# A change to a kernel

A Trainium2 kernel in raw Bass. Each change is traced through the code before it is run; then its result is given, and at the end why.

## The inputs

The reference program's inputs, by name, type and shape:

~~~text
x: float32 [16, 128, 128]
ctx_1024: float32 [16, 128, 128]
fside_Bx16xSxS2_0: float32 [16, 16, 128, 128]
L0_xattn_Wq: float32 [128, 128]
L0_xattn_bq: float32 [128]
L0_xattn_Wk: float32 [128, 128]
L0_xattn_bk: float32 [128]
L0_xattn_Wv: float32 [128, 128]
L0_xattn_bv: float32 [128]
L0_xattn_Wo: float32 [128, 128]
L0_xattn_bo: float32 [128]
L0_ffn_ln1_g: float32 [128]
L0_ffn_ln1_b: float32 [128]
L0_ffn_ln2_g: float32 [128]
L0_ffn_ln2_b: float32 [128]
L0_ffn_wq: float32 [128, 128]
L0_ffn_bq: float32 [128]
L0_ffn_wk: float32 [128, 128]
L0_ffn_bk: float32 [128]
L0_ffn_wv: float32 [128, 128]
L0_ffn_bv: float32 [128]
L0_ffn_wo: float32 [128, 128]
L0_ffn_bo: float32 [128]
L0_ffn_gate_w: float32 [128, 8]
L0_ffn_gate_b: float32 [8]
L0_ffn_w1: float32 [8, 128, 512]
L0_ffn_b1: float32 [8, 512]
L0_ffn_w2: float32 [8, 512, 128]
L0_ffn_b2: float32 [8, 128]
~~~

## The kernel

This version passes the check below. Parts that the changes do not touch are left out, as marked.

~~~python
import numpy as np
from contextlib import ExitStack
import concourse.bass as bass
from concourse import mybir
B, S, D = 16, 128, 128
NH, HD = 16, 8
E, F = 8, 512
FC = F // 128
EPS = 1e-5
SCALE = HD ** -0.5
G = 4
NG = NH // G
PAIR = 2 * S
NPAIR = B // 2
UNROLL = 4
NT = 3
ROWS = NT * NT * HD
KROWS = 96
VC = 32
MASKED = -1e30
TR = D // HD
TQ = S // TR
TILE = 128
NTILES = B * S // TILE + E - 1
TBUF = 4
WIDTH = 2 * D + 1
SELF, CROSS, FFN = 0, 1, 2
PERM_M = NG + 1
def wait(eng, sem, value, apart=None):
    if not isinstance(value, int) or value > 0:
        eng.wait_ge(sem, value)
        if apart is not None and not isinstance(value, int):
            eng.sem_inc(apart, 1)
class Step:
    def __init__(self, eng, layer, t):
        fixed = isinstance(t, int)
        snap = (lambda v: v) if fixed else eng.snap
        self.layer, self.t = layer, t
        self.first = snap(t * UNROLL)
        self.groups = snap(t * (UNROLL * NG))
        self.maxes = snap(t * (UNROLL * PERM_M))
    def batch(self, k):
        return self.first + (B * self.layer + k)
    def group(self, k, g):
        return self.groups + (B * NG * self.layer + k * NG + g)
    def maxuse(self, k, g):
        return self.maxes + (B * PERM_M * (self.layer - 1) + k * PERM_M + g)
    def pair(self, j):
        return self.t * 2 + (NPAIR * self.layer + j)
    def turn(self, j):
        return self.t + (NPAIR // 2 * self.layer + j // 2)
def build(nc, a, out):
    f32, bf16, i32 = mybir.dt.float32, mybir.dt.bfloat16, mybir.dt.int32
    ALU, ACT, AX = mybir.AluOpType, mybir.ActivationFunctionType, mybir.AxisListType
    ctx = ExitStack()
    with ctx:
        def sb(name, shape, dt=f32):
            return ctx.enter_context(nc.sbuf_tensor(name, shape, dt))
        def sem(name):
            return ctx.enter_context(nc.semaphore(name))
# ... lines 61 to 111 left out
        before = sb("before", [128, 128])
# ... lines 113 to 129 left out
        pb = ctx.enter_context(nc.psum_tensor("prep_bank", [128, 512], f32))
        fb = ctx.enter_context(nc.psum_tensor("finish_bank", [128, 512], f32))
        sbk = [ctx.enter_context(nc.psum_tensor(f"score_bank{i}", [128, G * S], f32)) for i in range(2)]
        mbk = [ctx.enter_context(nc.psum_tensor(f"max_bank{i}", [128, G * S], f32)) for i in range(2)]
        obk = [ctx.enter_context(nc.psum_tensor(f"out_bank{i}", [128, NG * S], f32)) for i in range(2)]
        scratch = nc.dram_tensor("parts_scratch", (2, 2, NT, HD, NH, PAIR), bf16, kind="Internal").ap()
        row_elems = NH * PAIR
        routed = nc.dram_tensor("routed_rows", (NTILES * TILE, WIDTH), f32, kind="Internal").ap()
        WRITES, READS = 2 * 16, (NT + 1) * 16
# ... lines 139 to 159 left out
        s_qk = sem("qk_ready")
        s_hi = sem("high_parts")
        s_r1 = sem("first_rest")
        s_mid = sem("middle_parts")
        s_lo = sem("low_parts")
        s_resbias = sem("residual_biased")
# ... lines 166 to 174 left out
        s_oevac = sem("out_copied")
        s_otr = sem("out_transposed")
        s_inv = sem("rowsum_inverted")
        s_invsel = sem("inverse_in_block")
# ... lines 179 to 205 left out
        P_CREDIT, PV_CREDIT, OEV_CREDIT, OTR_CREDIT, RES_CREDIT, MFREE_CREDIT = 2, 4, 2, 2, 1, 2
        SUM_CREDIT, COPY_CREDIT, HN2_CREDIT, MIDT_CREDIT, DN_CREDIT = 2, 2, 1, 1, 1
        block = ctx.enter_context(nc.Block())
        def steps(eng, layer, slot):
            def body(t, last):
                st = Step(eng, layer, t)
                for k in range(UNROLL):
                    slot(st, k, last)
            with eng.Fori(0, B // UNROLL - 1) as t:
                body(t, False)
            body(B // UNROLL - 1, True)
        def tile_slots(eng, slot):
            slot(0, 0)
            with eng.Fori(0, (NTILES - 3) // TBUF) as t:
                for k in range(1, TBUF + 1):
                    slot(eng.snap(t * TBUF + k), k)
            for s in range(NTILES - 2, NTILES + 1):
                slot(s, s)
        def due(s, k, ahead):
            return 0 <= s + ahead < NTILES if isinstance(s, int) else True
        @block.sync
        def _(sp):
# ... lines 228 to 239 left out
            sp.dma_start(gate_b[:], a["gate_b"].partition_broadcast(128)).then_inc(s_w, 16)
            def write_parts(layer, turn, i, pair_no):
                wait(sp, s_lo, pair_no + 1)
                wait(sp, s_stack[i], turn * READS)
                for w in range(1 if layer == SELF else 2):
                    sp.dma_start(scratch[i, w].rearrange("p d h k -> (d h) p k"),
                                 parts[:, i, :, w, :]).then_inc(s_wr[i], 16)
                if layer == SELF:
                    sp.sem_inc(s_wr[i], WRITES // 2)
            def read_stack(layer, turn, i, pair_no):
                wait(sp, s_wr[i], turn * WRITES + WRITES)
                wait(sp, s_e, pair_no * (2 * NG) - 2 * (2 * NG) + 2 * NG)
                wk = 0 if layer == SELF else 1
                for part in range(NT):
                    q_src = bass.AP(tensor=scratch.tensor, offset=scratch[i, 0, part].offset,
                                    ap=[[0, NT], [row_elems, HD], [1, row_elems]])
                    r0 = part * NT * HD
                    sp.dma_start(stack[r0:r0 + NT * HD, i, 0, :, :], q_src).then_inc(s_stack[i], 16)
                k_src = bass.AP(tensor=scratch.tensor, offset=scratch[i, wk].offset,
                                ap=[[0, NT], [row_elems, NT * HD], [1, row_elems]])
                sp.dma_start(stack[0:ROWS, i, 1, :, :], k_src).then_inc(s_stack[i], 16)
            def load_bias(n, batch_no, i, turn):
                wait(sp, s_e, (batch_no - 3) * NG)
                src = a["bias"][bass.ds(n, 1)].rearrange("o h q k -> q (o h) k")
                for half in range(2):
                    heads = slice(half * NH // 2, (half + 1) * NH // 2)
                    sp.dma_start(bias_in[:, i, heads, :], src[:, heads, :]).then_inc(s_bias[i], 16)
            def load_ctx(first, i, pair_no):
                wait(sp, s_t, pair_no - 1)
                sp.dma_start(ctx_in[:, i, :, :],
                             a["ctx"][bass.ds(first, 2)].rearrange("b s d -> s b d")).then_inc(s_ctx[i], 16)
            sp.wait_ge(s_dve_const, 1)
            for layer in (SELF, CROSS, FFN):
                z = Step(sp, layer, 0)
                if layer == CROSS:
# ... lines 275 to 278 left out
                if layer == SELF:
# ... lines 280 to 284 left out
                    sp.dma_start(routed.rearrange("(t p) w -> p t w", p=TILE),
                                 filler[:].unsqueeze(1).to_broadcast([128, NTILES, WIDTH])).then_inc(s_fill, 16)
                write_parts(layer, z.turn(0), 0, z.pair(0))
                read_stack(layer, z.turn(0), 0, z.pair(0))
                write_parts(layer, z.turn(1), 1, z.pair(1))
                def slot(st, k, last):
                    j = k // 2
                    if layer == CROSS and k % 2 == 0 and not last:
                        load_ctx(st.first + 2 * (j + 2), j, st.pair(j + 2))
                    if k % 2 == 0 and not (last and j == 1):
                        read_stack(layer, st.turn(j + 1), (j + 1) % 2, st.pair(j + 1))
                    if layer == CROSS and not (last and k >= 1):
                        load_bias(st.first + (k + 3), st.batch(k + 3), (k + 3) % 4, 0)
                    if k % 2 == 1 and not last:
                        write_parts(layer, st.turn(j + 2), j, st.pair(j + 2))
                steps(sp, layer, slot)
            sp.wait_ge(s_routed, 16 * B)
            def load_values(i, buf):
                wait(sp, s_xT, i + (1 - TBUF))
                sp.dma_start(tile_xn[:, buf, :], routed[bass.ds(i * TILE, TILE), 0:D]).then_inc(s_values[buf], 16)
            def load_residuals(i, buf):
                wait(sp, s_stored[buf], (i - buf) * (16 // TBUF))
                sp.dma_start(tile_res[:, buf, :], routed[bass.ds(i * TILE, TILE), D:WIDTH]).then_inc(s_residuals[buf], 16)
# ... lines 308 to 323 left out
        def _(pool):
# ... lines 325 to 357 left out
            def inverse_deviation(norm_no):
                wait(pool, s_mv, norm_no * 2 + 2, s_apart_pool)
                nc.gpsimd.tensor_scalar(vareps[:], meanvar[:, :, 1], EPS, None, ALU.add).then_inc(s_ve, 1)
                wait(pool, s_ve, norm_no + 1)
                nc.gpsimd.tensor_tensor(rstd[:], vareps[:], minus_half[:], ALU.pow).then_inc(s_rstd, 1)
            def norm_no(st, j):
                return st.pair(j) if st.layer < FFN else (st.t * 4 + (2 * NPAIR + 2 * j))
            def start_pair(st, j):
                inverse_deviation(norm_no(st, j))
                if st.layer == FFN:
                    inverse_deviation(norm_no(st, j) + 1)
                if st.layer != SELF:
                    wait(pool, s_xn, st.pair(j) * 2 + 2)
                    res = x_sb if st.layer == CROSS else y_sb
                    row = rows[:, 1 if st.layer == CROSS else 3, :]
                    for s in range(2):
                        r = res[:, st.first + (2 * j + s), :]
                        last = nc.gpsimd.tensor_tensor(r, r, row, ALU.add)
                    last.then_inc(s_resbias, 1)
            def low_parts(st, j):
                i = j % 2
                n = 1 if st.layer == SELF else 2
                wait(pool, s_mid, st.pair(j) + 1)
                nc.gpsimd.tensor_tensor(parts[:, i, 2, 0:n, :], rest[:, 0:n, :], parts[:, i, 1, 0:n, :],
                                        ALU.subtract).then_inc(s_lo, 1)
            def self_values(st, j):
                wait(pool, s_xn, st.pair(j) * 2 + 2)
                for s in range(2):
                    wait(pool, s_pv, (st.pair(j) * 2 - 2) * NG + PV_CREDIT, s_apart_pool)
                    nc.gpsimd.tensor_copy(vaug[:, (2 * j + s) % UNROLL, :, 0:HD],
                                          xn[:, j % 2, s, :].rearrange("p (d h) -> p h d", d=HD)).then_inc(s_v, 1)
            pool.wait_ge(s_dve_const, 2)
            for layer in (SELF, CROSS, FFN):
                z = Step(pool, layer, 0)
                start_pair(z, 0)
# ... lines 393 to 397 left out
                def slot(st, k, last):
                    j = k // 2
                    if k % 2 == 0 and not last:
                        start_pair(st, j + 2)
                    if k % 2 == 1:
                        if layer == SELF and not (last and j == 1):
                            self_values(st, j + 1)
                        if not last:
                            low_parts(st, j + 2)
                steps(pool, layer, slot)
# ... lines 408 to 422 left out
            def store_tile(i, buf):
                wait(pool, s_sum, i + (1 + SUM_CREDIT), s_apart_pool)
                nc.gpsimd.indirect_dma_start(
                    out=out.rearrange("b s d -> (b s) d"),
                    out_offset=bass.IndirectOffsetOnAxis(ap=tile_res[:, buf, :].bitcast(i32)[:, D:D + 1], axis=0),
                    in_=tile_res[:, buf, 0:D], in_offset=None,
                    bounds_check=B * S - 1, oob_is_err=False).then_inc(s_stored[buf], 16)
# ... lines 430 to 435 left out
        def _(pe):
            def mm(o, lhsT, rhs, start=True, stop=True, **kw):
                return nc.tensor.matmul(o, lhsT, rhs, start=start, stop=stop, **kw)
            def tr(o, src, stop=True):
                return nc.tensor.matmul(o, src, ident[:], start=True, stop=stop, is_transpose=True)
            def transposes(st, j):
                i = j % 2
                wait(pe, s_xn, st.pair(j) * 2 + 2)
                if st.layer == SELF:
                    wait(pe, s_r1, st.pair(j))
                elif st.layer == CROSS:
                    wait(pe, s_ctx[i], st.t * 16 + (j // 2 * 16 + 16))
                for s in range(2):
                    last = tr(pb[:, s * S:(s + 1) * S], xn[:, i, s, :])
                if st.layer == CROSS:
                    for s in range(2):
                        last = tr(pb[:, PAIR + s * S:PAIR + (s + 1) * S], ctx_in[:, i, s, :])
                last.then_inc(s_t, 1)
            def qk_products(st, j):
                i, key_side = j % 2, 1 if st.layer == CROSS else 0
                wq, wk = ("xq", "xk") if st.layer == CROSS else ("fq", "fk")
                wait(pe, s_hT, st.pair(j) + 1 - NPAIR)
                mm(pb[:, 0:PAIR], wx[wq][:], hT[:, i, 0, :])
                mm(pb[:, PAIR:2 * PAIR], wx[wk][:], hT[:, i, key_side, :]).then_inc(s_qkp, 1)
            def v_products(st, j):
                i, key_side = j % 2, 1 if st.layer == CROSS else 0
                wv = wx["xv" if st.layer == CROSS else "fv"]
                for s in range(2):
                    last = mm(pb[:, s * S:(s + 1) * S], hT[:, i, key_side, s * S:(s + 1) * S], wv[:])
                last.then_inc(s_vp, 1)
            def score_maxes(st, k, g):
                wait(pe, s_mfree, st.maxuse(k, g) + (1 - 2 + MFREE_CREDIT))
                if g == 0:
                    wait(pe, s_stack[k // 2 % 2], st.turn(k // 2) * READS + READS)
                i, s, bank = k // 2 % 2, k % 2, mbk[(k * PERM_M + g) % 2]
                for h in range(G):
                    last = mm(bank[:, h * S:(h + 1) * S],
                              stack[:, i, 0, g * G + h, s * S:(s + 1) * S], stack[:, i, 1, g * G + h, s * S:(s + 1) * S])
                last.then_inc(s_mp, 1)
            def max_transposed(st, k):
                wait(pe, s_mparts, st.batch(k) + (1 - B))
                wait(pe, s_mfree, st.maxuse(k, NG) + (1 - 2 + MFREE_CREDIT))
                bank = mbk[(k * PERM_M + NG) % 2]
                nc.tensor.transpose(bank[:].bitcast(bf16)[:, 0:128], maxparts[:], identb[:]).then_inc(s_mp, 1)
            def scores(st, k, g):
                i, s, bank = k // 2 % 2, k % 2, sbk[g % 2]
                wait(pe, s_p, st.group(k, g) + (1 - 2 + P_CREDIT))
                if g == 0:
                    wait(pe, s_stack[i], st.turn(k // 2) * READS + READS)
                    if st.layer == CROSS:
                        wait(pe, s_bias[k % 4], st.t * 32 + 32)
                    if st.layer != SELF:
                        wait(pe, s_mfree, st.maxuse(k, NG) + (1 + MFREE_CREDIT))
                for h in range(G):
                    o, head = bank[:, h * S:(h + 1) * S], g * G + h
                    q = stack[:, i, 0, head, s * S:(s + 1) * S]
                    key = stack[:, i, 1, head, s * S:(s + 1) * S]
                    if st.layer == SELF:
                        mm(o, identb[:], causal[:], stop=False)
                    elif st.layer == CROSS:
                        tr(o, bias_in[:, k % 4, head, :], stop=False)
                    last = mm(o, key, q, start=st.layer == FFN, stop=st.layer == SELF)
                    if st.layer != SELF:
                        last = mm(o, pick[:, head, :], maxT[:, k % 2, :], start=False)
                last.then_inc(s_e, 1)
            def add_outputs(st, k, g):
                wait(pe, s_p, st.group(k, g) + (1 + P_CREDIT))
                if g == 0:
                    wait(pe, s_v, st.batch(k) + (2 - k % 2))
                    wait(pe, s_oevac, st.batch(k) + (1 - 2 + OEV_CREDIT))
                for h in range(G):
                    last = mm(obk[k % 2][VC * h:VC * (h + 1), g * S:(g + 1) * S], vaug[:, k, g * G + h, :],
                              probs[:, g, h * S:(h + 1) * S], tile_position=(0, VC * h))
                last.then_inc(s_pv, 1)
            def out_transposed(st, k):
                wait(pe, s_oevac, st.batch(k) + (1 + OEV_CREDIT))
                wait(pe, s_res, st.batch(k) + (1 - 1 + RES_CREDIT))
                for g in range(NG):
                    last = tr(fb[:, g * S:(g + 1) * S], outT[:, k % 2, g * S:(g + 1) * S])
                last.then_inc(s_otr, 1)
            def attention_transposed(st, k):
                wait(pe, s_att, st.batch(k) + 1)
                tr(fb[:, 0:S], att[:]).then_inc(s_atr, 1)
            def out_projected(st, k):
                if st.layer == CROSS:
                    wait(pe, s_att, st.batch(k) + 1)
                    for d in range(HD):
                        last = mm(fb[:, 0:D], att_sel[:, d, :, :].rearrange("p h t -> p (h t)"), wxo[:, d, :],
                                  start=d == 0, stop=d == HD - 1)
                    last.then_inc(s_oproj, 1)
                else:
                    wait(pe, s_attT, st.batch(k) + (1 - 2 * B))
                    mm(fb[:, 0:D], attT[:], wx["fo"][:]).then_inc(s_oproj, 1)
            pe.sem_inc(s_pv, PV_CREDIT)
            pe.sem_inc(s_otr, OTR_CREDIT)
            pe.sem_inc(s_dn, DN_CREDIT)
            pe.wait_ge(s_pool_const, 12)
            pe.wait_ge(s_dve_const, 4)
            pe.wait_ge(s_w, 16 * 15)
            for layer in (SELF, CROSS, FFN):
                z = Step(pe, layer, 0)
                full = layer != SELF
                for j in range(2):
                    if layer == CROSS and j == 0:
                        pe.wait_ge(s_r1, NPAIR)
                    if layer == FFN and j == 0:
                        pe.wait_ge(s_v, 2 * B)
                    if full and j == 1:
                        wait(pe, s_v, z.batch(2))
                    transposes(z, j)
                    if full:
                        qk_products(z, j)
                        wait(pe, s_qk, z.pair(j) + 1 - NPAIR)
                    if full and j == 0:
                        v_products(z, 0)
                if full:
                    for g in range(NG):
                        score_maxes(z, 0, g)
                    max_transposed(z, 0)
                for g in range(NG // 2):
                    scores(z, 0, g)
                    if full:
                        score_maxes(z, 1, g)
                if full:
                    score_maxes(z, 1, 2)
                def slot(st, k, last):
                    j = k // 2
                    more = not (last and k >= UNROLL - 1)
                    more2 = not (last and k >= UNROLL - 2)
                    next_pair = k % 2 == 1 and not (last and j == 1)
                    pair_after = k % 2 == 0 and not last
                    add_outputs(st, k, 0)
                    if full and more:
                        score_maxes(st, k + 1, 3)
                    scores(st, k, 2)
                    add_outputs(st, k, 1)
                    scores(st, k, 3)
                    if full and more:
                        max_transposed(st, k + 1)
                    add_outputs(st, k, 2)
                    if more:
                        scores(st, k + 1, 0)
                    add_outputs(st, k, 3)
                    if pair_after:
                        if full:
                            wait(pe, s_v, st.batch(2 * (j + 1)))
                        transposes(st, j + 2)
                    if full and more2:
                        score_maxes(st, k + 2, 0)
                    out_transposed(st, k)
                    if more:
                        scores(st, k + 1, 1)
                    if full and more2:
                        score_maxes(st, k + 2, 1)
                    if full and pair_after:
                        qk_products(st, j + 2)
                    if full and next_pair:
                        wait(pe, s_qk, st.pair(j + (1 if last else 2)) + (1 - NPAIR))
                        v_products(st, j + 1)
                    if layer == FFN:
                        attention_transposed(st, k)
                    if full and more2:
                        score_maxes(st, k + 2, 2)
                    if full:
                        out_projected(st, k)
                steps(pe, layer, slot)
            pe.wait_ge(s_v, 3 * B)
            pe.wait_ge(s_res, 3 * B + RES_CREDIT)
            with pe.Fori(0, NPAIR // 2) as t:
                for i in range(2):
                    pe.wait_ge(s_xn, t * 4 + (3 * B + 2 + 2 * i))
                    pe.wait_ge(s_hn2, t * 2 + (i + HN2_CREDIT))
                    for s in range(2):
                        last = tr(pb[:, s * S:(s + 1) * S], xn[:, i, s, :])
                    last.then_inc(s_t, 1)
            pe.wait_ge(s_hn2, NPAIR + HN2_CREDIT)
            for n in range(B):
                last = mm(fb[:, n * E:(n + 1) * E], hn2T[:, n * S:(n + 1) * S], gate_w[:])
            last.then_inc(s_g, 1)
            pe.wait_ge(s_onehot, 1)
            mm(fb[:, 0:B * E], before[:], onehot[:].rearrange("p b e -> p (b e)"))
            mm(fb[:, B * E:2 * B * E], ones[:], onehot[:].rearrange("p b e -> p (b e)")).then_inc(s_rank, 1)
            def expert(i):
                return pe.value_load(tile_expert_i[0:1, i:i + 1] if isinstance(i, int)
                                     else tile_expert_i[0:1, bass.ds(i, 1)], min_val=0, max_val=E - 1)
            def tile_transposed(i, k):
                wait(pe, s_values[k % TBUF], (i - k % TBUF) * (16 // TBUF) + 16)
                wait(pe, s_tT, i - 1)
                tr((pb, fb)[k % 2][:, 0:S], tile_xn[:, k % TBUF, :]).then_inc(s_xT, 1)
            def hidden(i, k):
                e = expert(i)
                wait(pe, s_tT, i + 1)
                wait(pe, s_mid2, i - 1)
                mm(sbk[k % 2][:], hn2T_tile[:, k % 2, :], w1[:, bass.ds(e, 1), :].rearrange("p o f -> p (o f)")).then_inc(s_up, 1)
            def hidden_transposed(i, k):
                wait(pe, s_mid2, i + 1)
                wait(pe, s_midT, i + (1 - 2 + MIDT_CREDIT))
                for c in range(FC):
                    last = tr(mbk[k % 2][:, c * S:(c + 1) * S], mid[:, k % 2, c * 128:(c + 1) * 128])
                last.then_inc(s_midp, 1)
            def expert_output(i, k):
                e = expert(i)
                wait(pe, s_midT, i + (1 + MIDT_CREDIT))
                wait(pe, s_moe_out, i + (1 - 2 + SUM_CREDIT))
                for c in range(FC):
                    last = mm(obk[k % 2][:, 0:D], midT[:, k % 2, c * S:(c + 1) * S],
                              w2[:, bass.ds(e, 1), c, :].rearrange("p o d -> p (o d)"), start=c == 0, stop=c == FC - 1)
                last.then_inc(s_dn, 1)
            pe.wait_ge(s_moe, 64)
            pe.wait_ge(s_route, 1)
            tile_transposed(0, 0)
            tile_transposed(1, 1)
            hidden(0, 0)
            def expert_slot(s, k):
                if due(s, k, 1):
                    hidden(s + 1, k + 1)
                if due(s, k, 0):
                    hidden_transposed(s, k)
                if due(s, k, 2):
                    tile_transposed(s + 2, k + 2)
                if due(s, k, -1):
                    expert_output(s - 1, k - 1)
            tile_slots(pe, expert_slot)
        @block.scalar
        def _(act):
            def take_hT(st, j):
                i = j % 2
                wait(act, s_t, st.pair(j) + 1)
                wait(act, s_vp, st.pair(j) - NPAIR - 1)
                if st.layer == CROSS:
                    nc.scalar.copy(hT[:, i, :, :].rearrange("p a k -> p (a k)"), pb[:]).then_inc(s_hT, 1)
                else:
                    nc.scalar.activation(hT[:, i, 0, :], pb[:, 0:PAIR], ACT.Identity,
                                         bias=cols[:, 5:6], scale=cols[:, 4:5]).then_inc(s_hT, 1)
            def take_qk(st, j):
                wait(act, s_qkp, st.pair(j) + 1 - NPAIR)
                wait(act, s_r1, st.pair(j))
                if st.layer == CROSS:
                    nc.scalar.activation(qk[:, 0, :], pb[:, 0:PAIR], ACT.Identity, bias=xbq_scaled[:], scale=SCALE)
                    nc.scalar.activation(qk[:, 1, :], pb[:, PAIR:2 * PAIR], ACT.Identity,
                                         bias=cols[:, 1:2], scale=1.0).then_inc(s_qk, 1)
                else:
                    nc.scalar.activation(qk[:, 0, :], pb[:, 0:PAIR], ACT.Identity, bias=cols[:, 2:3], scale=1.0)
                    nc.scalar.activation(qk[:, 1, :], pb[:, PAIR:2 * PAIR], ACT.Identity,
                                         bias=cols[:, 3:4], scale=1.0).then_inc(s_qk, 1)
            def high_parts(st, j, writes):
                i = j % 2
                wait(act, s_wr[i], writes)
                if st.layer == SELF:
                    wait(act, s_t, st.pair(j) + 1)
                    nc.scalar.copy(parts[:, i, 0, 0, :], pb[:, 0:PAIR]).then_inc(s_hi, 1)
                else:
                    wait(act, s_qk, st.pair(j) + 1 - NPAIR)
                    nc.scalar.copy(parts[:, i, 0, :, :], qk[:]).then_inc(s_hi, 1)
            def middle_parts(st, j):
                i, n = j % 2, 1 if st.layer == SELF else 2
                wait(act, s_r1, st.pair(j) + 1)
                nc.scalar.copy(parts[:, i, 1, 0:n, :], rest[:, 0:n, :]).then_inc(s_mid, 1)
            def exponentials(st, k, g):
                wait(act, s_e, st.group(k, g) + 1)
                wait(act, s_pv, st.group(k, g) + (1 - 4 + PV_CREDIT))
                nc.scalar.activation(probs[:, g, :], sbk[g % 2][:], ACT.Exp,
                                     scale=1.0 if st.layer == CROSS else SCALE).then_inc(s_p, 1)
            def take_out(st, k):
                wait(act, s_pv, st.group(k, NG) + PV_CREDIT)
                wait(act, s_otr, st.batch(k) + (1 - 2 + OTR_CREDIT))
                nc.scalar.copy(outT[:, k % 2, :], obk[k % 2][:]).then_inc(s_oevac, 1)
            def take_attT(st, k):
                wait(act, s_atr, st.batch(k) + (1 - 2 * B))
                nc.scalar.copy(attT[:], fb[:, 0:S]).then_inc(s_attT, 1)
            act.sem_inc(s_p, P_CREDIT)
            act.sem_inc(s_oevac, OEV_CREDIT)
            act.sem_inc(s_copied, COPY_CREDIT)
            act.sem_inc(s_hn2, HN2_CREDIT)
            act.sem_inc(s_midT, MIDT_CREDIT)
            act.wait_ge(s_dve_const, 5)
            for layer in (SELF, CROSS, FFN):
                z = Step(act, layer, 0)
                full = layer != SELF
                for j in range(2):
                    if full:
                        take_hT(z, j)
                        take_qk(z, j)
                    high_parts(z, j, z.turn(j) * WRITES)
                    middle_parts(z, j)
                for g in range(NG // 2):
                    exponentials(z, 0, g)
                def slot(st, k, last):
                    j = k // 2
                    more = not (last and k >= UNROLL - 1)
                    pair_after = k % 2 == 0 and not last
                    parts_due = k % 2 == 1 and not last
                    exponentials(st, k, 2)
                    if parts_due and full:
                        take_qk(st, j + 2)
                    exponentials(st, k, 3)
                    if parts_due and full:
                        high_parts(st, j + 2, st.turn(j + 2) * WRITES)
                    if pair_after and not full:
                        high_parts(st, j + 2, st.turn(j + 2) * WRITES)
                    if more:
                        exponentials(st, k + 1, 0)
                    take_out(st, k)
                    if pair_after and full:
                        take_hT(st, j + 2)
                    if more:
                        exponentials(st, k + 1, 1)
                    if parts_due:
                        middle_parts(st, j + 2)
                    if layer == FFN:
                        take_attT(st, k)
                steps(act, layer, slot)
            act.wait_ge(s_e, 2 * B * NG)
            with act.Fori(0, NPAIR // 2) as t:
                for i in range(2):
                    n = act.snap(t * 2 + i)
                    act.wait_ge(s_xn, n * 2 + (3 * B + 2))
                    nc.scalar.copy(rows_out[:, bass.ds(n * 2, 2), 0:D], xn[:, i, :, :]).then_inc(s_copied, 1)
                    act.wait_ge(s_t, n + (3 * NPAIR + 1))
                    nc.scalar.activation(hn2T[:, bass.ds(n * PAIR, PAIR)], pb[:, 0:PAIR], ACT.Identity,
                                         bias=cols[:, 7:8], scale=cols[:, 6:7]).then_inc(s_hn2, 1)
            def take_tile(i, k):
                act.wait_ge(s_xT, i + 1)
                wait(act, s_up, i - 1)
                nc.scalar.activation(hn2T_tile[:, k % 2, :], (pb, fb)[k % 2][:, 0:S], ACT.Identity,
                                     bias=cols[:, 7:8], scale=cols[:, 6:7]).then_inc(s_tT, 1)
            def rectify(i, k):
                act.wait_ge(s_midp, i + 1)
                wait(act, s_dn, i + (1 - 2 + DN_CREDIT))
                nc.scalar.activation(midT[:, k % 2, :], mbk[k % 2][:], ACT.Relu).then_inc(s_midT, 1)
            take_tile(0, 0)
            take_tile(1, 1)
            def expert_slot(s, k):
                if due(s, k, 0):
                    rectify(s, k)
                if due(s, k, 2):
                    take_tile(s + 2, k + 2)
            tile_slots(act, expert_slot)
        @block.vector
        def _(dve):
            nc.vector.memset(stack[64:KROWS, :, :, :, :], 0.0).then_inc(s_dve_const, 1)
            nc.vector.memset(vaug[:], 0.0).then_inc(s_chain, 1)
            dve.wait_ge(s_chain, 1)
            nc.vector.memset(vaug[:, :, :, HD:HD + 1], 1.0).then_inc(s_dve_const, 1)
            nc.vector.memset(maxparts[:], 0.0).then_inc(s_dve_const, 1)
            nc.vector.memset(ones[:], 1.0).then_inc(s_chain, 1)
            nc.vector.memset(prefix[:], 0.0).then_inc(s_chain, 1)
            nc.vector.memset(starts[:], 0.0).then_inc(s_chain, 1)
            dve.wait_ge(s_pool_const, 6)
            nc.vector.tensor_copy(identb[:], ident[:]).then_inc(s_dve_const, 1)
            dve.wait_ge(s_w, 16 * 15)
            nc.vector.tensor_scalar(xbq_scaled[:], cols[:, 0:1], SCALE, None, ALU.mult).then_inc(s_dve_const, 1)
            dve.sem_inc(s_res, RES_CREDIT)
            dve.sem_inc(s_mfree, MFREE_CREDIT)
            dve.sem_inc(s_moe_out, SUM_CREDIT)
            dve.sem_inc(s_sum, SUM_CREDIT)
            dve.wait_ge(s_x, 32)
            def norm_no(st, j):
                return st.pair(j) if st.layer < FFN else (st.t * 4 + (2 * NPAIR + 2 * j))
            def row_stats(src, no):
                wait(dve, s_rstd, no, s_apart_dve)
                for s in range(2):
                    last = nc.vector.bn_stats(stats[:, s, :], src(s))
                last.then_inc(s_stats, 1)
                wait(dve, s_stats, no + 1, s_apart_dve)
                for s in range(2):
                    nc.vector.bn_aggr(meanvar[:, s, :], stats[:, s, :]).then_inc(s_mv, 1)
            def normalise(dst, src, no, sem_done):
                wait(dve, s_mv, no * 2 + 2)
                wait(dve, s_rstd, no + 1)
                for s in range(2):
                    nc.vector.tensor_scalar(dst(s), src(s), meanvar[:, s, 0:1], rstd[:, s:s + 1],
                                            ALU.subtract, ALU.mult).then_inc(sem_done, 1)
            def x_rows(st, j):
                return lambda s: x_sb[:, st.first + (2 * j + s), :]
            def y_rows(st, j):
                return lambda s: y_sb[:, st.first + (2 * j + s), :]
            def xn_rows(j, layer=FFN):
                if layer == SELF:
                    return lambda s: xn[:, j % 2, s, :].rearrange("p (d h) -> p h d", d=HD)
                return lambda s: xn[:, j % 2, s, :]
            def norm_stats(st, j):
                row_stats(x_rows(st, j), norm_no(st, j))
            def norm_between(st, j):
                if st.layer == FFN:
                    no = norm_no(st, j)
                    normalise(y_rows(st, j), x_rows(st, j), no, s_y)
                    wait(dve, s_y, st.first + (2 * j + 2))
                    row_stats(y_rows(st, j), no + 1)
            def norm_rows(st, j):
                no = norm_no(st, j) + (1 if st.layer == FFN else 0)
                src = y_rows(st, j) if st.layer == FFN else x_rows(st, j)
                wait(dve, s_t, st.pair(j) - 1)
                if st.layer == SELF:
                    wait(dve, s_v, (st.pair(j) - 1) * 2)
                if st.layer == SELF:
                    rows_in = src
                    src = lambda s: rows_in(s).rearrange("p (h d) -> p h d", d=HD)
                normalise(xn_rows(j, st.layer), src, no, s_xn)
            def first_rest(st, j):
                i = j % 2
                wait(dve, s_hi, st.pair(j) + 1)
                wait(dve, s_lo, st.pair(j))
                if st.layer == SELF:
                    nc.vector.tensor_tensor(rest[:, 0, :], pb[:, 0:PAIR], parts[:, i, 0, 0, :],
                                            ALU.subtract).then_inc(s_r1, 1)
                else:
                    nc.vector.tensor_tensor(rest[:], qk[:], parts[:, i, 0, :, :], ALU.subtract).then_inc(s_r1, 1)
            def take_values(st, j):
                wait(dve, s_vp, st.pair(j) + 1 - NPAIR)
                wait(dve, s_pv, (st.pair(j) * 2 - 2) * NG + PV_CREDIT)
                row = rows[:, 0 if st.layer == CROSS else 2, :]
                for s in range(2):
                    nc.vector.tensor_tensor(vaug[:, (2 * j + s) % UNROLL, :, 0:HD],
                                            pb[:, s * S:(s + 1) * S].rearrange("p (h d) -> p h d", d=HD),
                                            row.rearrange("p (h d) -> p h d", d=HD), ALU.add).then_inc(s_v, 1)
            def row_maxes(st, k, g):
                bank = mbk[(k * PERM_M + g) % 2]
                if st.layer == CROSS and g == 0:
                    wait(dve, s_bias[k % 4], (st.t + k // 4) * 32 + 32)
                wait(dve, s_mp, st.maxuse(k, g) + 1, s_apart_dve)
                if st.layer == CROSS:
                    for h in range(G):
                        head = g * G + h
                        last = nc.vector.tensor_tensor_reduce(
                            out=bank[:, h * S:(h + 1) * S], in0=bank[:, h * S:(h + 1) * S], in1=bias_in[:, k % 4, head, :], scale=1.0,
                            scalar=-3.0e38, op0=ALU.add, op1=ALU.max, accum_out=rowmax[:, head:head + 1])
                else:
                    last = nc.vector.tensor_reduce(rowmax[:, g * G:(g + 1) * G],
                                                   bank[:].rearrange("p (h k) -> p h k", h=G), AX.X, ALU.max)
                last.then_inc(s_mfree, 1)
            def max_parts(st, k):
                wait(dve, s_mfree, st.maxuse(k, NG) + MFREE_CREDIT)
                nc.vector.tensor_scalar(maxparts[:, 0:NH], rowmax[:], -1.0, None, ALU.mult).then_inc(s_mhi, 1)
                wait(dve, s_mhi, st.batch(k) + (1 - B))
                nc.vector.scalar_tensor_tensor(out=maxparts[:, NH:2 * NH], in0=rowmax[:], scalar=-1.0,
                                               in1=maxparts[:, 0:NH], op0=ALU.mult,
                                               op1=ALU.subtract).then_inc(s_mparts, 1)
            def take_maxT(st, k):
                wait(dve, s_mp, st.maxuse(k, NG) + 1)
                wait(dve, s_e, (st.batch(k) - 1) * NG)
                nc.vector.tensor_copy(maxT[:, k % 2, :],
                                      mbk[(k * PERM_M + NG) % 2][:].bitcast(bf16)[:, 0:128]).then_inc(s_mfree, 1)
            def attention(st, k):
                wait(dve, s_otr, st.batch(k) + (1 + OTR_CREDIT))
                o = fb[:].rearrange("p (h c) -> p h c", c=VC)
                nc.vector.reciprocal(rowsum_inv[:], o[:, :, HD]).then_inc(s_inv, 1)
                wait(dve, s_inv, st.batch(k) + 1)
                if st.layer == CROSS:
                    nc.vector.tensor_tensor(inv_sel[:], rowsum_inv[:].unsqueeze(2).to_broadcast([128, NH, TQ]),
                                            in_block[:].unsqueeze(1).to_broadcast([128, NH, TQ]),
                                            ALU.mult).then_inc(s_invsel, 1)
                    wait(dve, s_invsel, st.batch(k) + (1 - B))
                    nc.vector.tensor_tensor(
                        att_sel[:], o[:, :, 0:HD].rearrange("p h d -> p d h").unsqueeze(3).to_broadcast([128, HD, NH, TQ]),
                        inv_sel[:].unsqueeze(1).to_broadcast([128, HD, NH, TQ]), ALU.mult).then_inc(s_att, 1)
                    return
                nc.vector.tensor_tensor(att[:].rearrange("p (h d) -> p h d", d=HD), o[:, :, 0:HD],
                                        rowsum_inv[:].unsqueeze(2).to_broadcast([128, NH, HD]),
                                        ALU.mult).then_inc(s_att, 1)
                if st.layer == SELF:
                    wait(dve, s_att, st.batch(k) + 1)
                    r = x_sb[:, st.first + k, :]
                    nc.vector.tensor_tensor(r, r, att[:], ALU.add).then_inc(s_res, 1)
            def residual(st, k):
                res = x_sb if st.layer == CROSS else y_sb
                if k % 2 == 0:
                    wait(dve, s_resbias, st.pair(k // 2) + (1 - NPAIR))
                wait(dve, s_oproj, st.batch(k) + (1 - B))
                r = res[:, st.first + k, :]
                nc.vector.tensor_tensor(r, fb[:, 0:D], r, ALU.add).then_inc(s_res, 1)
            for layer in (SELF, CROSS, FFN):
                z = Step(dve, layer, 0)
                full = layer != SELF
                if layer != SELF:
                    wait(dve, s_res, B * layer + RES_CREDIT)
                for j in range(2):
                    norm_stats(z, j)
                    norm_between(z, j)
                    norm_rows(z, j)
                    first_rest(z, j)
                    if full and j == 0:
                        take_values(z, 0)
                if full:
                    for g in range(NG):
                        row_maxes(z, 0, g)
                    max_parts(z, 0)
                    take_maxT(z, 0)
                    for g in range(NG - 1):
                        row_maxes(z, 1, g)
                def slot(st, k, last):
                    j = k // 2
                    more = not (last and k >= UNROLL - 1)
                    more2 = not (last and k >= UNROLL - 2)
                    next_pair = k % 2 == 1 and not (last and j == 1)
                    pair_after = k % 2 == 0 and not last
                    rest_due = k % 2 == 1 and not last
                    if pair_after:
                        norm_stats(st, j + 2)
                    if full and more:
                        row_maxes(st, k + 1, 3)
                        max_parts(st, k + 1)
                    if pair_after:
                        norm_between(st, j + 2)
                    if full and more:
                        take_maxT(st, k + 1)
                    if pair_after:
                        norm_rows(st, j + 2)
                    if rest_due:
                        first_rest(st, j + 2)
                    if full and more2:
                        row_maxes(st, k + 2, 0)
                    attention(st, k)
                    if full and more2:
                        row_maxes(st, k + 2, 1)
                    if full and next_pair:
                        take_values(st, j + 1)
                    if full and more2:
                        row_maxes(st, k + 2, 2)
                    if full:
                        residual(st, k)
                steps(dve, layer, slot)
            dve.wait_ge(s_res, 3 * B + RES_CREDIT)
            with dve.Fori(0, NPAIR // 2) as t:
                for i in range(2):
                    n = dve.snap(t * 2 + i)
                    rows_of = lambda s: y_sb[:, n * 2 + s, :]
                    row_stats(rows_of, n + 4 * NPAIR)
                    dve.wait_ge(s_t, n + (3 * NPAIR - 1))
                    dve.wait_ge(s_copied, n + (1 - 2 + COPY_CREDIT))
                    normalise(xn_rows(i), rows_of, n + 4 * NPAIR, s_xn)
            chain = [4]
            def link(ins):
                chain[0] += 1
                ins.then_inc(s_chain, 1)
                dve.wait_ge(s_chain, chain[0])
            over_b = lambda t: t.unsqueeze(1).to_broadcast([128, B, E])
            over_e = lambda t: t.unsqueeze(2).to_broadcast([128, B, E])
            dve.wait_ge(s_g, 1)
            link(nc.vector.tensor_tensor(logits[:], fb[:, 0:B * E].rearrange("p (b e) -> p b e", e=E),
                                         over_b(gate_b[:]), ALU.add))
            link(nc.vector.tensor_reduce(best[:], logits[:], AX.X, ALU.max))
            link(nc.vector.tensor_tensor(is_best[:], logits[:], over_e(best[:]), ALU.is_equal))
            link(nc.vector.scalar_tensor_tensor(out=place[:], in0=is_best[:], scalar=-float(E), in1=over_b(expert_no[:]),
                                                op0=ALU.mult, op1=ALU.add))
            link(nc.vector.tensor_reduce(first_best[:], place[:], AX.X, ALU.min))
            nc.vector.scalar_tensor_tensor(
                out=onehot[:], in0=over_e(first_best[:]), scalar=float(E), in1=over_b(expert_no[:]),
                op0=ALU.add, op1=ALU.is_equal).then_inc(s_onehot, 1)
            dve.wait_ge(s_rank, 1)
            half_b, half_e = B // 2, E // 2
            link(nc.vector.tensor_copy(prefix[:, 0, half_b:, :],
                                       fb[:, B * E:2 * B * E].rearrange("p (b e) -> p b e", e=E)))
            i, step = 0, 1
            while step < B:
                link(nc.vector.tensor_tensor(prefix[:, 1 - i, half_b:, :], prefix[:, i, half_b:, :],
                                             prefix[:, i, half_b - step:half_b - step + B, :], ALU.add))
                i, step = 1 - i, step * 2
            link(nc.vector.tensor_tensor(over_end[:], prefix[:, i, half_b + B - 1, :].unsqueeze(2).to_broadcast([128, E, B]),
                                         tile_ends[:].unsqueeze(1).to_broadcast([128, E, B]), ALU.is_gt))
            link(nc.vector.tensor_reduce(starts[:, 0, half_e:], over_end[:], AX.X, ALU.add))
            j, step = 0, 1
            while step < E:
                link(nc.vector.tensor_tensor(starts[:, 1 - j, half_e:], starts[:, j, half_e:],
                                             starts[:, j, half_e - step:half_e - step + E], ALU.add))
                j, step = 1 - j, step * 2
            start = starts[:, j, half_e - 1:half_e - 1 + E]
            link(nc.vector.tensor_tensor(place_in[:], fb[:, 0:B * E].rearrange("p (b e) -> p b e", e=E),
                                         prefix[:, i, half_b - 1:half_b - 1 + B, :], ALU.add))
            link(nc.vector.scalar_tensor_tensor(out=place[:], in0=over_b(start), scalar=float(TILE), in1=place_in[:],
                                                op0=ALU.mult, op1=ALU.add))
            link(nc.vector.tensor_tensor(place_in[:], place[:], onehot[:], ALU.mult))
            link(nc.vector.tensor_reduce(position[:], place_in[:], AX.X, ALU.add))
            link(nc.vector.tensor_copy(position_i[:], position[:]))
            link(nc.vector.tensor_tensor(started[:], tile_no[0:1, :].unsqueeze(2).to_broadcast([1, NTILES, E]),
                                         starts[0:1, j, half_e - 1:half_e - 1 + E].unsqueeze(1).to_broadcast([1, NTILES, E]),
                                         ALU.is_ge))
            link(nc.vector.tensor_reduce(tile_expert[:], started[:], AX.X, ALU.add))
            nc.vector.tensor_scalar(tile_expert_i[:], tile_expert[:], -1.0, None, ALU.add).then_inc(s_route, 1)
            dve.wait_ge(s_route, 1)
            dve.wait_ge(s_moe, 64)
            def expert(i):
                return dve.value_load(tile_expert_i[0:1, i:i + 1] if isinstance(i, int)
                                      else tile_expert_i[0:1, bass.ds(i, 1)], min_val=0, max_val=E - 1)
            def hidden_biased(i, k):
                e = expert(i)
                dve.wait_ge(s_up, i + 1)
                wait(dve, s_midp, i - 1)
                nc.vector.tensor_tensor(mid[:, k % 2, :], sbk[k % 2][:],
                                        b1_rows[:, bass.ds(e, 1), :].rearrange("p o f -> p (o f)"),
                                        ALU.add).then_inc(s_mid2, 1)
            def tile_summed(i, k):
                e = expert(i)
                dve.wait_ge(s_dn, i + (1 + DN_CREDIT))
                wait(dve, s_sum, i + (1 - 2 + SUM_CREDIT))
                nc.vector.tensor_tensor(moe[:, k % 2, :], obk[k % 2][:, 0:D],
                                        b2_rows[:, bass.ds(e, 1), :].rearrange("p o d -> p (o d)"),
                                        ALU.add).then_inc(s_moe_out, 1)
                dve.wait_ge(s_moe_out, i + (1 + SUM_CREDIT))
                dve.wait_ge(s_residuals[k % TBUF], (i - k % TBUF) * (16 // TBUF) + 16)
                r = tile_res[:, k % TBUF, 0:D]
                nc.vector.tensor_tensor(r, r, moe[:, k % 2, :], ALU.add).then_inc(s_sum, 1)
            hidden_biased(0, 0)
            def expert_slot(s, k):
                if due(s, k, 1):
                    hidden_biased(s + 1, k + 1)
                if due(s, k, -1):
                    tile_summed(s - 1, k - 1)
            tile_slots(dve, expert_slot)
def kernel(**inputs):
# ... lines 1046 to 1063 left out
    aps = {k: nc.dram_tensor("in_" + k, v.shape, mybir.dt.from_np(v.dtype), kind="ExternalInput").ap()
           for k, v in arrays.items()}
    out = nc.dram_tensor("out", (B, S, D), mybir.dt.float32, kind="ExternalOutput").ap()
# ... lines 1067 to 1070 left out
~~~

## The check

Each version is built for the chip and then run in the instruction-level simulator with its race detector on. The run must end, and the outputs must be finite and agree with the reference within bounds. A version can fail by a data race, a semaphore race, a deadlock, NaN or inf, wrong values, a read of memory that it has not written, or a refusal by the build. The simulator fills memory that was never written with NaN and refuses most reads of bytes that still belong to an earlier tile.

## Change 1, to the kernel above

~~~diff
--- before.py
+++ after.py
@@ -576,13 +576,13 @@
                     if more:
                         scores(st, k + 1, 0)
                     add_outputs(st, k, 3)
+                    if full and more2:
+                        score_maxes(st, k + 2, 0)
+                    out_transposed(st, k)
                     if pair_after:
                         if full:
                             wait(pe, s_v, st.batch(2 * (j + 1)))
                         transposes(st, j + 2)
-                    if full and more2:
-                        score_maxes(st, k + 2, 0)
-                    out_transposed(st, k)
                     if more:
                         scores(st, k + 1, 1)
                     if full and more2:
@@ -726,11 +726,9 @@
                     pair_after = k % 2 == 0 and not last
                     parts_due = k % 2 == 1 and not last
                     exponentials(st, k, 2)
-                    if parts_due and full:
-                        take_qk(st, j + 2)
                     exponentials(st, k, 3)
-                    if parts_due and full:
-                        high_parts(st, j + 2, st.turn(j + 2) * WRITES)
+                    if parts_due:
+                        middle_parts(st, j + 2)
                     if pair_after and not full:
                         high_parts(st, j + 2, st.turn(j + 2) * WRITES)
                     if more:
@@ -740,10 +738,11 @@
                         take_hT(st, j + 2)
                     if more:
                         exponentials(st, k + 1, 1)
-                    if parts_due:
-                        middle_parts(st, j + 2)
                     if layer == FFN:
                         take_attT(st, k)
+                    if pair_after and full:
+                        take_qk(st, j + 2)
+                        high_parts(st, j + 2, st.turn(j + 2) * WRITES)
                 steps(act, layer, slot)
             act.wait_ge(s_e, 2 * B * NG)
             with act.Fori(0, NPAIR // 2) as t:
@@ -935,16 +934,18 @@
                     if full and more:
                         row_maxes(st, k + 1, 3)
                         max_parts(st, k + 1)
-                    if pair_after:
-                        norm_between(st, j + 2)
+                    if rest_due:
+                        first_rest(st, j + 2)
                     if full and more:
                         take_maxT(st, k + 1)
                     if pair_after:
-                        norm_rows(st, j + 2)
-                    if rest_due:
-                        first_rest(st, j + 2)
+                        norm_between(st, j + 2)
+                        if layer != FFN:
+                            norm_rows(st, j + 2)
                     if full and more2:
                         row_maxes(st, k + 2, 0)
+                    if pair_after and layer == FFN:
+                        norm_rows(st, j + 2)
                     attention(st, k)
                     if full and more2:
                         row_maxes(st, k + 2, 1)
~~~

### Trace

1. The diff, hunk by hunk.
   - PE slot: `score_maxes(st, k + 2, 0)` and `out_transposed(st, k)` move ahead of `transposes(st, j + 2)`. Touches pb, mbk, fb, and s_t, s_mfree, s_oevac, s_res, s_otr.
   - ACT slot, first part: `take_qk` and the full-layer `high_parts` leave the odd slots, and `middle_parts` moves up to just after `exponentials(st, k, 3)`. Touches qk, parts, rest, pb.
   - ACT slot, end: the old `middle_parts` goes, while `take_qk` and `high_parts` reappear after `take_attT` on even k for full layers.
   - DVE slot: `first_rest` moves before `take_maxT`, `norm_between` after it; `norm_rows` comes later for FFN. Touches rest, y_sb, xn.

2. PE, layer SELF, t=0, k=0 (j=0, full False, pair_after True). The new order is add_outputs(0,0), scores(0,2), add_outputs(0,1), scores(0,3), add_outputs(0,2), scores(1,0), add_outputs(0,3), out_transposed(0), transposes(2), scores(1,1). `score_maxes` is skipped in SELF. The first wait of `out_transposed` is `wait(pe, s_oevac, st.batch(k) + (1 + OEV_CREDIT))`, which is 0+1+2 = 3.

3. Who raises s_oevac? `act.sem_inc(s_oevac, OEV_CREDIT)` gives 2, and `take_out` ends in `.then_inc(s_oevac, 1)`. The value 3 therefore needs take_out(0) on ACT. Its second wait, s_res >= 0+(1-1+1) = 1, is met by `dve.sem_inc(s_res, RES_CREDIT)`.

4. ACT, same slot. The order is exponentials(0,2), exponentials(0,3), then `if pair_after and not full: high_parts(st, j + 2, ...)`, exponentials(1,0), take_out(0). The diff keeps the SELF `high_parts` call in place, ahead of take_out. In SELF it runs `wait(act, s_t, st.pair(j) + 1)` with j=2, which is 2+1 = 3.

5. Who raises s_t to 3? The printed prologue runs `transposes(z, j)` for j=0 and 1, so s_t is 2. The third increment is transposes(2) in PE slot 0, now issued behind out_transposed(0). The later s_t increments on PE are further down the same stream.

6. Could either engine pass its wait by another route? PE waits for take_out(0), which lies behind high_parts(2) on ACT; ACT waits for transposes(2), which lies behind out_transposed(0) on PE. The Trainium skill states that each engine has its own instruction stream and that the engines synchronize only through semaphores. Its matmul reordering pulls LDWEIGHTS ahead only, while MATMULs keep program order, and an explicit wait in front holds them anyway. Neither increment can arrive. In the old order transposes(2) came first, so s_t reached 3 before PE waited on s_oevac.

7. Does execution reach that point? exponentials(0,2) needs s_e >= 3 and s_pv >= 2+(1-4+4) = 3; the PE credit is already 4, so it passes once scores(0,2) has run. exponentials(0,3) needs s_e >= 4 and s_pv >= 4. add_outputs(0,3) needs s_p >= 3+1+2 = 6: credit 2 plus four exponentials is 6, so PE gets to out_transposed. scores(1,0) needs s_p >= 4+(1-2+2) = 5, which is met. high_parts(2) first waits s_wr[0] >= turn(2)*WRITES = 32, raised by the first turn's 16 from DMA plus the explicit 16, so it reaches the s_t wait. Both engines arrive, on every schedule.

8. Remaining places, CROSS and FFN. There take_hT(j+2) follows take_out on ACT, so the new PE order closes no such cycle. take_qk on even k waits on s_qkp from the same PE slot and on `s_r1 >= pair`. At CROSS k=0, that is first_rest of pairs 0 and 1, done in the prologue; at k=2 it is first_rest of pair 2, which DVE issues in slot 1. pb stays ordered: v_products waits on s_qk for the next pair, and transposes waits on s_v.

9. DVE. In SELF slot 0 the moved lines leave the same order as before: norm_stats, norm_between (empty), norm_rows, attention. attention(0) needs s_otr >= 3, from out_transposed(0), so DVE stalls as well. The early `middle_parts` still waits on s_r1 at odd k. In SELF k=1, first_rest(2) waits on s_hi >= 3, from that same blocked high_parts(2). None of these sites precedes the stall or supplies the missing increments.

10. Weighing. The cycle between s_oevac and s_t, in the first slot of SELF, is certain and comes before any later-layer effect. No unordered access appears before it, since the prologue and what the first slot of SELF issues ahead of the stall are unchanged. The forecast is that PE and ACT wait on each other for ever.

Verdict before the run: it deadlocks (chance of passing: 2 in 100).

### Result

The version deadlocked.

~~~text
DeadlockException: Deadlock detected!
simulate(): machine quiescent with 8 timeline(s) still parked — deadlock:
  Core 0: ACT waits for PE, PE waits for ACT.
  The program has branches, so an instruction said to be still to come may never run.
  Core 0: ACT is stuck at I-4308 (TensorCopy, kernel.py:686): transposed (Sem124) is 2 and must be >= 3. PE I-1150 (Matmult, kernel.py:440) would add 1, but comes 8 instructions after I-1134, where PE is stuck; 11 more instructions would add to it.
  Core 0: PE is stuck at I-1134 (EventSemaphore, just before kernel.py:440): out_copied (Sem142) is 2 and must be >= 3. ACT I-4322 (TensorCopy, kernel.py:702) would add 1, but comes 6 instructions after I-4308, where ACT is stuck; 23 more instructions would add to it.
  Core 0: PL is stuck at I-612 (TensorTensor, kernel.py:381): middle_parts (Sem130) is 2 and must be >= 3. ACT I-4337 (TensorCopy, kernel.py:693) would add 1, but comes 15 instructions after I-4308, where ACT is stuck; 9 more instructions would add to it.
  Core 0: DVE is stuck at I-5187 (Reciprocal, kernel.py:881): out_transposed (Sem143) is 2 and must be >= 3. PE I-1138 (Matmult, kernel.py:440) would add 1, but comes 4 instructions after I-1134, where PE is stuck; 23 more instructions would add to it.
  Core 0: SP is stuck at I-6874 (FusedRegOps, just before kernel.py:245): low_parts (Sem131) is 2 and must be >= 3. PL I-612 (TensorTensor, kernel.py:381) would add 
~~~

## Trying a fix

Step 6 found this cycle: ACT's "transposed (Sem124)" wait for 3 is s_t in the SELF high_parts; PE's "out_copied (Sem142)" wait for 3 is s_oevac in out_transposed. Moving high_parts behind take_out breaks it and keeps the new PE order.

~~~diff
--- before.py
+++ after.py
@@ -730,9 +730,9 @@
                     if parts_due:
                         middle_parts(st, j + 2)
-                    if pair_after and not full:
-                        high_parts(st, j + 2, st.turn(j + 2) * WRITES)
                     if more:
                         exponentials(st, k + 1, 0)
                     take_out(st, k)
+                    if pair_after and not full:
+                        high_parts(st, j + 2, st.turn(j + 2) * WRITES)
                     if pair_after and full:
                         take_hT(st, j + 2)
~~~

In SELF, take_out(0) now needs only add_outputs(0,3) and met credits, so s_oevac reaches 3, out_transposed(0) runs, and transposes(2) raises s_t to 3 for high_parts(2). No count changes. exponentials(1,1) stays behind high_parts, but PE issues scores(1,1) after the transposes. The risk is a fault in CROSS or FFN, where take_qk, first_rest and norm_rows moved; their waits appear to point to earlier work. Chance of passing: 85 in 100.

The patched version passed the check.

The run confirms that ending the crossed wait in SELF suffices; the later moves were not tested alone, and the patched version was not run on a chip. The patch cures the fault and keeps the new PE order. It gives up issuing SELF `high_parts` ahead of `exponentials(st, k + 1, 0)` and `take_out(st, k)`. The forecast's "earlier work" is inexact: `take_qk` waits on `s_qkp` from the same PE slot.

## Why change 1 failed

The deciding rule comes from the code and from the Trainium skill's overview page: each engine runs its own instruction stream, and the engines synchronize only through semaphores. Before the change, PE issued `transposes` ahead of `out_transposed`, which made ACT's early `high_parts` safe in SELF. A chip would hang on the same semaphore values (not run).

The trace in hindsight. Steps 2 to 6 decided it, and the result confirms the two values that steps 3 and 5 give. Step 7 holds when recounted: `s_p` reaches 2 + 4 = 6, and `s_wr[0]` reaches 16 + 16 = 32 before ACT waits on `s_t`. It leaves unsaid that PE's first `add_outputs` waits for `s_v` and SP's first `write_parts` for `s_lo`; the Pool calls that raise these for pair 0 are likely among the left-out lines, but the message shows both engines past those waits. Step 9's DVE stall is confirmed too. Step 8's view that CROSS and FFN close no such cycle agrees with the patched version, which keeps the new PE order there and passes. No second fault showed.

To carry over. When a block that waits on another engine is moved ahead of a block that signals that engine, check each layer's branch on the other engine for a wait on that signal ahead of the increment the moved block needs. Here only SELF had one. Such a cycle can also close through a third engine, so follow each wait on to the engine that must end it.
